# A change to a kernel

A Trainium2 kernel in raw Bass. Each change is traced through the code before it is run; then its result is given, and at the end why.

## The kernel

This version passes the check below. Parts that the changes do not touch are left out, as marked.

~~~python
import concourse.bass as bass
from concourse import mybir
F32 = mybir.dt.float32
BF16 = mybir.dt.bfloat16
F32R = mybir.dt.float32r
U32 = mybir.dt.uint32
ALU = mybir.AluOpType
ACT = mybir.ActivationFunctionType
AX = mybir.AxisListType.X
P = 128
C = 256
CT = C // P
NB, T = 4, 256
TOK = NB * T
TT = TOK // P
HALF = 512
NH = TOK // HALF
# ... lines 18 to 23 stand in the diff
    return slice(h * HALF, (h + 1) * HALF)
def tile(i, n=P):
    return slice(i * n, (i + 1) * n)
def flat(a):
    return a.rearrange("p a b -> p (a b)")
class Steps:
    def __init__(self, nc, name):
        self.sem, self.n = nc.alloc_semaphore(name), 0
# ... lines 32 to 34 left out
class Signal:
    def __init__(self, sem, base=0):
        self.sem, self.base, self.total = sem, base, base
    def up(self, n=1):
        self.total += n
        return self.sem
    def at(self, n):
        return self.sem, self.base + n
class Kernel:
    def __init__(self, nc, d, out):
        self.nc, self.d, self.out = nc, d, out
        self.base = (nc.sbuf_base + 63) // 64 * 64
        self.signals, self.spare, self.kept = {}, [], set()
        self.v_steps, self.a_steps = Steps(nc, "vector_steps"), Steps(nc, "scalar_steps")
        self.fences = nc.alloc_semaphore("stage_fence")
        self.pairs = [nc.alloc_psum_tensor(f"bank{i}", [P, 2, 512], F32) for i in range(4)]
        self.banks = [self.pairs[i // 2][:, i % 2, :] for i in range(8)]
        b = self.buf
        self.XT, self.XC = b("residual", [P, CT, TOK]), b("conditioned", [P, CT, TOK])
# ... lines 54 to 60 left out
        self.factors = [b(f"factor{i}", [P, CT, TOK]) for i in range(3)]
        self.low = self.base
        self.kv, self.kvg = b("side", [P, CT, TOK]), b("side_gain", [P, CT, TOK])
        self.ek, self.ekv = b("ek", [P, CT, TOK]), b("ekv", [P, CT, TOK])
        first = self.base
        self.m_cond = b("cond", [P, NB, d["cond"].shape[1]])
        self.at(first)
        self.euk_at = self.base
        self.euk = b("wkv_euk", [P, TOK])
        self.nf, self.df = b("wkv_nf", [P, TOK]), b("wkv_df", [P, TOK])
        self.backward_at = self.base
# ... lines 72 to 77 stand in the diff
            size *= n
        a = self.nc.alloc_sbuf_tensor_at(name, shape, dt, offset=self.base)
        self.base += (size + 31) // 32 * 32
        return a
    def at(self, base):
        self.base = base
# ... lines 84 to 96 left out
        at = self.d["vec_offsets"][name] + n
# ... lines 98 to 109 left out
    last = None
    for n, (lhs, rhs) in enumerate(pairs):
        last = e.matmul(out, lhs, rhs, start=start and n == 0, stop=stop and n == len(pairs) - 1, skip_group_check=True)
# ... lines 113 to 117 left out
    for at, (l, ct) in enumerate(jobs):
# ... lines 119 to 163 left out
def wkv_finish(k, e, job):
# ... lines 165 to 168 left out
    e.tensor_tensor(k.factors[SLOT[l]][:, ct, :], k.nb[j % 2][:, :], k.db[j % 2][:, :], ALU.mult).then_inc(k["factor_ready"].up(), 1)
# ... lines 170 to 188 left out
def condition_scalar(k, e, l):
# ... lines 190 to 200 stand in the diff
    signal, count = ready
    e.wait_ge(*signal.at(count))
    e.activation(sq[:, :, half(h)], src[:, :, half(h)], ACT.Square).then_inc(k["squares"].up(), 1)
def norm_root(k, e, n, h, rs, eps, bank):
    e.wait_ge(*k["square_sums"].at(2 * n + h + 1))
    e.activation(rs[:, half(h)], bank[:, :], ACT.Ln, scale=1.0 / C, bias=k.eps_col(eps)).then_inc(k.a_steps.sem, 1)
# ... lines 207 to 211 left out
        last = e.scalar_tensor_tensor(dst[:, ct, half(h)], src[:, ct, half(h)], k.vcol(wname, ct), rs[:, half(h)], ALU.mult, ALU.mult)
# ... lines 213 to 257 left out
def first_scans(k, e, q, x, before, behind, done):
    h, ct = q // 2, q % 2
    for i in range(2):
        b, o = 2 * h + i, ct * HALF + i * T
        dec, xs = k.decay[:, 0, ct, b:b + 1], x[:, ct, b * T:(b + 1) * T]
        e.tensor_tensor_scan(before[:, o + 1:o + T], xs[:, 0:T - 1], dec.to_broadcast([P, T - 1]), 0.0, ALU.add, ALU.mult).then_inc(done.up(), 1)
        e.tensor_tensor_scan(behind[:, o:o + T][:, ::-1], dec.to_broadcast([P, T]), xs[:, ::-1], 0.0, ALU.mult, ALU.add).then_inc(done.up(), 1)
# ... lines 265 to 288 left out
    e.tensor_tensor(k.XC[:, :, half(h)], k.XC[:, :, half(h)], k.factors[0][:, :, half(h)], ALU.mult).then_inc(k["conditioned"].up(), 1)
# ... lines 290 to 434 left out
def linear_vector(k, e):
    m, banks = k.linear, k.banks
# ... lines 437 to 507 left out
# ... lines 508 to 513 stand in the diff
def linear_apply(k, e, h):
# ... lines 515 to 517 left out
        last = e.scalar_tensor_tensor(m.o[:, c, half(h)], m.o[:, c, half(h)], m.w12[:, c:c + 1], m.rs[:, half(h)], ALU.mult, ALU.mult)
# ... lines 519 to 556 left out
    m, banks = k.linear, k.banks
# ... lines 558 to 597 left out
    m, t, tt = k.linear, n // 4 % 2, 4 * (n // 8) + n % 4
    if n:
        e.wait_ge(*k["l0_values_out"].at(n))
    mm(e, k.banks[7][:, tile(n % 2)], [(m.sq[:, c, tile(tt)], m.wqkv[:, c, 2 * C + t * P:2 * C + (t + 1) * P]) for c in range(CT)]).then_inc(k["l0_values"].up(), 1)
# ... lines 602 to 613 left out
def linear_tensor(k, e):
    m, banks = k.linear, k.banks
# ... lines 616 to 634 left out
    for n in range(m.UNITS + 1):
# ... lines 636 to 693 left out
        if n < m.UNITS and n % 2 == 0:
# ... lines 695 to 697 left out
            e.matmul(banks[1][:, P:2 * P], m.kt[s % 2][:, :], m.values(n), start=True, stop=True, skip_group_check=True).then_inc(k["l0_state"].up(), 1)
    e.wait_ge(*k["l0_masked"].at(m.UNITS))
    for c, a in enumerate((m.kb[0], m.qs[0])):
        e.wait_ge(*k["l0_squares"].at(c + 1))
        last = e.matmul(banks[2][:, :], m.wsq[:, c, :], a[:, :], start=c == 0, stop=c == CT - 1, skip_group_check=True)
    last.then_inc(k["square_sums"].up(), 1)
# ... lines 704 to 715 stand in the diff
        last = e.transpose(k.banks[6 + tt // 4][0:n, tile(tt % 4)], src[:, tt, :], k.ident[:, :])
        if tt % 4 == 3:
            last.then_inc(done.up(), 1)
def rows_vector(k, e, n, dst, done):
    for h in range(NH):
        e.wait_ge(*done.at(h + 1))
        e.tensor_copy(dst[0:n, half(h)], k.banks[6 + h][0:n, :]).then_inc(k.v_steps.sem, 1)
        last = k.v_tick()
    return last
def pick_top(k, e, scores, taken, hot, revi, tmp, n, after):
# ... lines 726 to 737 left out
    e.tensor_tensor(hot, hot, revi, ALU.mult).then_inc(k.v_steps.sem, 1)
# ... lines 739 to 741 left out
    e.tensor_tensor(hot, revi, bc(mx), ALU.is_equal).then_inc(k.v_steps.sem, 1)
    return k.v_tick()
class Top1:
    E, F = 8, 512
# ... lines 746 to 748 left out
    def __init__(self, k):
        k.at(k.high)
        b, E, F, FT = k.buf, self.E, self.F, self.FT
# ... lines 752 to 758 stand in the diff
        self.gate, self.pos = b("m0_gate", [P, TT]), b("m0_pos", [P, TT])
# ... lines 760 to 772 left out
    def slots(self):
        return self.const[:, 0:self.BLOCKS]
    def row(self):
        return self.const[:, self.BLOCKS:self.BLOCKS + 1]
    def resets(self):
# ... lines 778 to 788 stand in the diff
    e.dma_start(m.sorted.rearrange("(s p) c -> p s c", p=P), m.zero[:, :].unsqueeze(1).to_broadcast([P, m.BLOCKS, C])).then_inc(k["m0_cleared"].up(16), 16)
    e.wait_ge(*k["m0_scattered"].at(16 * TT))
    for i in range(3):
        s = slice(5 * i, 5 * i + 5)
        e.dma_start(m.xst[:, s, :], m.sorted[5 * i * P:5 * (i + 1) * P, :].rearrange("(s p) c -> p s c", p=P)).then_inc(k[f"load_m0_x{i}"].up(16), 16)
    for s in range(m.BLOCKS):
        e.wait_ge(*k["m0_out"].at(s + 1))
        e.dma_start(m.results[s * P:(s + 1) * P, :], m.o[s % m.NX][:, :]).then_inc(k[f"store_m0_{s % m.NX}"].up(16), 16)
def top1_places(k, e):
    m, banks, E = k.top1, k.banks, k.top1.E
# ... lines 799 to 808 left out
    e.tensor_tensor_scan(flat(m.cum[:, :, :]), m.resets(), flat(m.tot[:, :, :]), 0.0, ALU.mult, ALU.add).then_inc(st, 1)
# ... lines 810 to 838 left out
def top1_shared_product(k, e, n):
    s = k.top1.s[n % 4][:, :]
    e.wait_ge(*k["m0_shared_gate"].at(n + 1))
    e.tensor_tensor(s, s, k.banks[5 + 2 * (n % 2)][:, :], ALU.mult).then_inc(k["m0_shared_product"].up(), 1)
def top1_shared_add(k, e, part):
    for c in range(CT):
        for h in range(NH):
            o = k.XT[:, c, half(h)]
            e.wait_ge(*k["m0_shared_down"].at(4 * part + 4))
# ... lines 848 to 854 stand in the diff
    e.tensor_reduce(m.gate[:, :], m.lg[:, :, :], AX, ALU.max).then_inc(k["m0_best"].up(), 1)
    n = pick_top(k, e, m.lg[:, :, :], None, m.hot[:, :, :], m.revi[:, :, :], m.tmp, m.E, k.v_steps.n)
# ... lines 857 to 873 left out
    run_out(background)
    arrive(k, e)
    for h in range(NH):
        for c in range(CT):
# ... lines 878 to 883 stand in the diff
        e.wait_ge(*k["m0_shared_down"].at(n - 3))
    e.activation(k.top1.s[n % 4][:, :], k.banks[4 + 2 * (n % 2)][:, :], ACT.Silu).then_inc(k["m0_shared_gate"].up(), 1)
def top1_scalar(k, e):
    m, banks = k.top1, k.banks
# ... lines 888 to 890 left out
    for tt in range(TT):
# ... lines 892 to 897 left out
    def x_out(s):
# ... lines 899 to 901 left out
        e.copy(flat(m.xs[s % 2][:, :, :]), banks[0][:, 0:C]).then_inc(k["m0_xs"].up(), 1)
    x_out(0)
    for s in range(m.BLOCKS + 2):
# ... lines 905 to 917 left out
        if 0 <= o < m.BLOCKS:
# ... lines 919 to 921 left out
            e.copy(flat(m.ht[o % 2][:, :, :]), banks[1][:, :]).then_inc(k["m0_ht"].up(), 1)
# ... lines 923 to 930 left out
def top1_pool(k, e):
# ... lines 932 to 936 left out
    for tt in range(TT):
# ... lines 938 to 940 left out
        at = bass.IndirectOffsetOnAxis(ap=m.row_at[:, s:s + 1], axis=0)
# ... lines 942 to 949 left out
    for tt in range(TT):
# ... lines 951 to 962 stand in the diff
    e.wait_ge(*k["load_m0_shared"].at(32))
    e.wait_ge(*k["m0_x_ready"].at(TT))
    def shared(n, last):
        if n < last:
# ... lines 967 to 971 left out
            f, x = n // 2, [k.XC[:, c, half(n % 2)] for c in range(CT)]
# ... lines 973 to 975 left out
        if o >= last - 4:
            e.wait_ge(*k["m0_shared_product"].at(o + 1))
            for c in range(CT):
                done = mm(e, banks[c * NH + o % 2][:, :], [(m.sd[:, o // 2, tile(c)], m.s[o % 4][:, :])], start=o % 4 < 2, stop=o % 4 >= 2)
            done.then_inc(k["m0_shared_down"].up(), 1)
# ... lines 981 to 1029 left out
class Banded:
# ... lines 1031 to 1036 left out
    def __init__(self, k):
# ... lines 1038 to 1054 left out
        low = k.base
# ... lines 1056 to 1093 left out
def banded_blocks(k, e, n, queries, done):
# ... lines 1095 to 1100 left out
    e.tensor_tensor(m.qb[hh][:, 8 * g:8 * g + 8, :].rearrange("p w (h q) -> p w h q", q=m.Q), src, own, ALU.mult).then_inc(done.up(), 1)
def banded_add(k, e, h, c, bank):
# ... lines 1103 to 1106 left out
    e.tensor_tensor(o, o, bank[:, :], ALU.add).then_inc(added.up(), 1)
def banded_vector(k, e):
    m, banks = k.banded, k.banks
# ... lines 1110 to 1114 left out
    for h in range(NH):
        e.wait_ge(*k["b_mean"].at(h + 1))
        mean = m.rs[:, half(h)].unsqueeze(1).to_broadcast([P, CT, HALF])
        e.tensor_tensor(m.xn[:, :, half(h)], k.XC[:, :, half(h)], mean, ALU.subtract).then_inc(k["b_centred"].up(), 1)
# ... lines 1119 to 1127 left out
    for n in range(m.GROUPS + 1):
# ... lines 1129 to 1145 left out
            e.tensor_tensor(s, s, wide(2, o), ALU.mult).then_inc(k["b_normal"].up(), 1)
# ... lines 1147 to 1152 stand in the diff
    m = k.banded
    kw = m.kw[n % 2][:, :, :].rearrange("p (b w) s -> p b w s", b=2)
    src = bank[:, :].rearrange("p (b w q) -> p b w q", b=2, q=m.Q)
# ... lines 1156 to 1162 left out
def banded_queries(k, e, n, bank):
# ... lines 1164 to 1167 left out
    e.copy(m.qs[:, :], bank[:, :]).then_inc(k["b_queries"].up(), 1)
def banded_scalar(k, e):
    m, banks = k.banded, k.banks
# ... lines 1171 to 1180 left out
    for tt in range(TT):
# ... lines 1182 to 1184 left out
    for n in range(m.GROUPS + 2):
        o = n - 2
        if o >= 0:
# ... lines 1188 to 1190 left out
            e.copy(flat(m.pt[o % 2][:, :, :]), banks[2][:, :]).then_inc(k["b_turned_out"].up(), 1)
# ... lines 1192 to 1225 left out
        e.tensor_tensor(k.XT[:, :, half(h)], k.XT[:, :, half(h)], k.XC[:, :, half(h)], ALU.add).then_inc(k["b_residual"].up(), 1)
# ... lines 1227 to 1230 left out
def banded_tensor(k, e):
    m, banks = k.banded, k.banks
# ... lines 1233 to 1247 left out
    for tt in range(TT):
# ... lines 1249 to 1259 left out
    for n in range(m.GROUPS + 2):
# ... lines 1261 to 1298 left out
        if o >= 0:
# ... lines 1300 to 1309 left out
            for w in range(8):
                i, j = w % 2, w // 2
                rows = slice(64 * i, 64 * i + 64)
                last = e.matmul(out[:, i, tile(j)], m.vw[rows, 16 * h + 4 * g + j, tile(hh)], m.pt[o % 2][rows, j, :], start=True, stop=True, skip_group_check=True)
# ... lines 1314 to 1317 left out
class Lora:
    E, F = 8, 896
    FT = F // P
# ... lines 1321 to 1334 stand in the diff
        after = k.base
# ... lines 1336 to 1344 left out
    def order(self):
        out = []
        for ft in range(self.FT + 1):
            if ft < self.FT:
                out.append((ft, 0))
# ... lines 1350 to 1359 stand in the diff
    for a, name in ((m.w1, "r_w1"), (m.w3, "r_w3"), (m.b1, "r_b1"), (m.b3, "r_b3"), (m.a2, "r_a2"), (m.b2, "r_b2"), (m.w2, "r_w2")):
        e.dma_start(a[:, :, :], d[name]).then_inc(k["load_r"].up(16), 16)
def lora_vector(k, e):
    m, banks, E = k.lora, k.banks, k.lora.E
    def bc(a, n=E):
        return a.unsqueeze(2).to_broadcast([P, TT, n])
    def settled():
# ... lines 1367 to 1373 stand in the diff
    e.tensor_tensor(pr, pr, bc(st[:, 0, :]), ALU.subtract).then_inc(k["r_shifted"].up(), 1)
    e.wait_ge(*k["r_exp"].at(1))
    e.tensor_reduce(st[:, 0, :], pr, AX, ALU.add).then_inc(k.v_steps.sem, 1)
# ... lines 1377 to 1379 left out
    e.tensor_tensor(pr, pr, bc(st[:, 0, :]), ALU.mult).then_inc(k.v_steps.sem, 1)
# ... lines 1381 to 1385 left out
    for i in range(2):
        e.tensor_tensor(m.tmp[:, 1, :, 0:8], pr, hot[:, :, 8 * i:8 * i + 8], ALU.mult).then_inc(k.v_steps.sem, 1)
# ... lines 1388 to 1400 left out
    for h in range(NH):
# ... lines 1402 to 1431 left out
# ... lines 1432 to 1437 stand in the diff
def lora_scalar(k, e):
    m, banks = k.lora, k.banks
    e.wait_ge(*k["r_shifted"].at(1))
    e.activation(m.pr[:, :, :], m.pr[:, :, :], ACT.Exp).then_inc(k["r_exp"].up(), 1)
# ... lines 1442 to 1463 left out
def lora_pool(k, e):
    m = k.lora
    for h in range(NH):
        at = {u: n for n, u in enumerate(m.order())}
# ... lines 1468 to 1472 left out
# ... lines 1473 to 1479 stand in the diff
    e.wait_ge(*k["load_r_first"].at(64))
    units = m.order()
    at = {u: n for n, u in enumerate(units)}
    for h in range(NH):
# ... lines 1484 to 1487 left out
        for c in range(CT):
# ... lines 1489 to 1492 left out
            for j, w in enumerate((m.a1, m.a3)):
# ... lines 1494 to 1497 left out
                mm(e, banks[4 + j][:, :], [(w[:, x, tile(c)], k.XC[:, x, half(h)]) for x in range(CT)]).then_inc(k["r_low"].up(), 1)
# ... lines 1499 to 1501 left out
        def low(ft, i):
# ... lines 1503 to 1549 left out
        self.end = k.base
# ... lines 1551 to 1654 left out
def grouped_vector(k, e):
# ... lines 1656 to 1659 left out
    for n in range(m.PASSES):
        new, now, old = grouped_pieces(m, n)
        for s in range(m.UNITS):
# ... lines 1663 to 1665 left out
            if s in (6, 7) and old is not None:
# ... lines 1667 to 1672 stand in the diff
            if s == 0 and now is not None:
# ... lines 1674 to 1813 left out
def grouped_project(k, e, f, j):
# ... lines 1815 to 1818 left out
    bank = grouped_free(k, e, f, j)
    mm(e, bank[:, :], [(m.wqk[:, c, hd * D:(hd + 1) * D], k.XC[:, c, half(f % 2)]) for c in range(CT)]).then_inc(k["g_projected"].up(), 1)
def grouped_project_gate(k, e, f, i):
    m, D = k.grouped, k.grouped.D
    e.wait_ge(*k["load_g_gv"].at(16 * (f // 2 + 1)))
    bank = grouped_free(k, e, f, 5 + i)
# ... lines 1825 to 1833 left out
        at = (f % 2) * 4 + x
        last = mm(e, k.banks[7][:, tile(x)], [(k.XC[:, c, tile(at)], m.wgv[:, c, m.R * D:(m.R + 1) * D]) for c in range(CT)])
# ... lines 1836 to 1842 left out
def grouped_scores(k, e, a, u):
# ... lines 1844 to 1846 left out
    bank = k.banks[3 + n % 2]
# ... lines 1848 to 1858 left out
        last = e.transpose(k.banks[5][:, tile(hd)], m.pp[4 * b + hd][:, tile(j)], k.ident[:, :])
# ... lines 1860 to 1906 left out
class Quantised:
    I = 704
    OT = 2 * 704 // P
    IT = 6
    ROWS = OT + CT
    CHUNKS = [(0, 512), (512, 512), (1024, 2 * 704 - 1024)]
    def __init__(self, k):
        b, I, IT, ROWS = k.buf, self.I, self.IT, self.ROWS
        k.at(k.high)
        self.w1f, self.inv, self.w2f = b("q_w1f", [P, CT, 2 * I]), b("q_inv", [P, ROWS * P]), b("q_w2f", [P, IT, C])
        k.at(k.grouped.end)
        self.ws = b("q_ws", [P, 2, ROWS])
        low = k.base
        self.raw = [b(f"q_raw{i}", [P, 4 * C]) for i in range(2)]
        k.at(low)
        self.w1t, self.w2t = b("q_w1t", [P, CT, 2 * I], BF16), b("q_w2t", [P, IT, C], BF16)
        self.kept = k.nc.dram_tensor("q_scales", [2, ROWS * P], F32).ap()
        k.at(k.high)
        self.sb, self.st = b("q_sb", [P, ROWS * P]), b("q_st", [P, 4, 16])
        self.xt, self.xb = [b(f"q_x{i}", [P, C]) for i in range(2)], [b(f"q_xb{i}", [P, C], BF16) for i in range(2)]
        self.xqt = [b(f"q_xqt{i}", [P, CT, P], BF16) for i in range(2)]
        self.tmp, self.g = [b(f"q_t{i}", [P, I]) for i in range(2)], [b(f"q_g{i}", [P, 2 * I]) for i in range(2)]
        self.hb, self.hqt = [b(f"q_hb{i}", [P, I], BF16) for i in range(2)], [b(f"q_hqt{i}", [P, IT, P], BF16) for i in range(2)]
        self.ob = [b(f"q_ob{i}", [P, C]) for i in range(2)]
# ... lines 1931 to 1970 left out
def quantise(k, e, st, src, c, done):
# ... lines 1972 to 1979 left out
    e.tensor_scalar(src, src, ROUND + 127.0, ROUND - 127.0, ALU.min, ALU.max).then_inc(done.up(), 1)
def quantised_vector(k, e):
    m, banks, I = k.quantised, k.banks, k.quantised.I
    e.wait_ge(*k["load_q_scales"].at(16))
    for n in range(TT + 7):
        tt = n - 7
# ... lines 1986 to 1991 stand in the diff
            if tt % 4 == 3:
                e.drain().then_inc(k["residual"].up(), 1)
        tt = n - 6
# ... lines 1995 to 2000 left out
        tt = n - 4
# ... lines 2002 to 2008 left out
        tt = n - 3
# ... lines 2010 to 2014 left out
        tt = n - 1
# ... lines 2016 to 2018 left out
def quantised_scalar(k, e):
    m, banks, I = k.quantised, k.banks, k.quantised.I
    pb = [banks[5][:, :].bitcast(BF16), banks[6][:, :].bitcast(BF16)]
    for n in range(TT + 6):
        tt = n - 5
        if 0 <= tt < TT:
# ... lines 2025 to 2028 left out
            e.copy(flat(m.hqt[i][:, 0:m.IT - 1, :]), pb[1][:, 0:(m.IT - 1) * P]).then_inc(k["q_ht_out"].up(), 1)
            e.copy(m.hqt[i][0:64, m.IT - 1, :], pb[1][0:64, (m.IT - 1) * P:m.IT * P]).then_inc(k["q_ht_out"].up(), 1)
        tt = n - 2
        if 0 <= tt < TT:
# ... lines 2033 to 2036 left out
            e.copy(flat(m.xqt[i][:, :, :]), pb[0][:, 0:C]).then_inc(k["q_xt_out"].up(), 1)
        tt = n
# ... lines 2039 to 2043 left out
        tt = n - 4
# ... lines 2045 to 2049 left out
        tt = n - 3
# ... lines 2051 to 2056 left out
        tt = n - 1
# ... lines 2058 to 2063 left out
    m, banks, I = k.quantised, k.banks, k.quantised.I
    pb = [banks[5][:, :].bitcast(BF16), banks[6][:, :].bitcast(BF16)]
    for n in range(TT + 7):
        tt = n - 6
# ... lines 2068 to 2074 left out
        tt = n - 5
# ... lines 2076 to 2084 left out
        tt = n
# ... lines 2086 to 2093 left out
        tt = n - 2
# ... lines 2095 to 2101 left out
        tt = n - 5
# ... lines 2103 to 2109 left out
        tt = n - 2
# ... lines 2111 to 2118 left out
class Selective:
    EI, N, ET = 512, 16, 4
    NP = 8
    NBU = 4
    JOBS = [(h, et, np) for h in range(NH) for et in range(4) for np in range(8)]
    def __init__(self, k):
        b, ET, N, EI = k.buf, self.ET, self.N, self.EI
        k.at(k.low)
        self.win, self.wsk, self.wout = b("s_win", [P, CT, EI]), b("s_wsk", [P, CT, EI]), b("s_wout", [P, ET, C])
        self.wd1, self.wd2, self.wbc = b("s_wd1", [P, ET, P]), b("s_wd2", [P, 1, EI]), b("s_wbc", [P, ET, 2 * N])
        self.an = b("s_an", [P, ET, N])
        self.u, self.dl, self.du, self.sp = [b(n, [P, ET, TOK]) for n in ("s_u", "s_dl", "s_du", "s_sp")]
        self.y, self.sk = self.dl, self.sp
        self.bc3, self.pick3 = b("s_bc3", [6 * N, TOK], BF16), b("s_pick3", [6 * N, 2 * N], BF16)
        self.rs, self.r1 = b("s_rs", [P, TOK]), b("s_r1", [P, TOK])
        self.rest = [b(f"s_rest{i}", [2 * N, HALF]) for i in range(2)]
        self.middle = [b(f"s_middle{i}", [2 * N, HALF], BF16) for i in range(2)]
        low = k.base
        self.sq = b("s_sq", [P, CT, TOK])
        self.up = [[b(f"s_up{h}{et}", [P, 2, T + 3]) for et in range(ET)] for h in range(NH)]
        k.at(low)
# ... lines 2140 to 2145 stand in the diff
    for a, name in ((m.wd1, "s_wd1"), (m.wd2, "s_wd2"), (m.an, "s_alog"), (m.wbc, "s_wbc"), (m.wsk, "s_wskip"), (m.wout, "s_wout")):
        e.dma_start(a[:, :, :], d[name]).then_inc(k["load_s"].up(16), 16)
def selective_conv(k, e, h, et):
    m = k.selective
    up, n = m.up[h][et], 4 * (4 * h + et)
# ... lines 2151 to 2157 left out
def selective_rows(k, e, h):
    m, N = k.selective, k.selective.N
    bank, rest, middle = k.banks[4 + 2 * h][0:2 * N, :], m.rest[h][:, :], m.middle[h][:, :]
    e.wait_ge(*k["s_bc"].at(h + 1))
    e.wait_ge(*k["s_picks"].at(3))
    e.tensor_copy(m.bc3[0:2 * N, half(h)], bank).then_inc(k.v_steps.sem, 1)
    e.wait_ge(k.v_steps.sem, k.v_tick())
    e.tensor_tensor(rest, bank, m.bc3[0:2 * N, half(h)], ALU.subtract).then_inc(k.v_steps.sem, 1)
# ... lines 2166 to 2172 left out
def selective_positive(k, e, h, et):
    m = k.selective
    bank = k.banks[5 - et % 2 if h else et]
    e.wait_ge(*k["s_abs"].at(4 * h + et + 1))
    e.tensor_scalar(m.dl[:, et, half(h)], bank[:, :], k.vcol("s_bd2", et), 0.0, ALU.add, ALU.max).then_inc(k["s_positive"].up(), 1)
# ... lines 2178 to 2193 left out
def selective_vector(k, e):
    m, banks, N, ET = k.selective, k.banks, k.selective.N, k.selective.ET
# ... lines 2196 to 2222 left out
    last = len(m.JOBS)
    for n in range(last + 1):
        if n < last:
# ... lines 2226 to 2228 left out
            e.tensor_tensor_scan(b, flat(k.pairs[n % 2][:, :, :]), b, 0.0, ALU.mult, ALU.add).then_inc(k["s_scanned"].up(), 1)
# ... lines 2230 to 2240 left out
        if n >= 1:
# ... lines 2242 to 2244 left out
            e.tensor_tensor(b, b, flat(k.pairs[2][:, :, :]), ALU.mult).then_inc(k["s_weighted"].up(), 1)
# ... lines 2246 to 2252 left out
            selective_add(k, e, 0, (n - 42) // 4)
# ... lines 2254 to 2259 stand in the diff
    m, banks, ET = k.selective, k.banks, k.selective.ET
    norm_scalar(k, e, 3, k.XC, m.sq, m.rs, 1e-5, (k["conditioned"], 12))
# ... lines 2262 to 2364 left out
def selective_tensor(k, e):
    m, banks, ET, N = k.selective, k.banks, k.selective.ET, k.selective.N
# ... lines 2367 to 2380 left out
    def low(h):
# ... lines 2382 to 2420 left out
    last = len(m.JOBS)
# ... lines 2422 to 2476 left out
class Top4:
    E, I, K = 16, 176, 4
    Q = E * I // P
    SI = 2 * I
# ... lines 2481 to 2490 stand in the diff
        self.tmp, self.st, self.middle = b("e_tmp", [P, 2, TT, 16]), b("e_st", [P, TT]), b("e_middle", [E, TOK], BF16)
        self.wgu, self.wd = [b(f"e_wgu{j}", [P, CT, 2, P]) for j in range(4)], [b(f"e_wd{j}", [P, C]) for j in range(4)]
        self.wsp = [[b(f"e_wsp{j}{i}", [P, CT, 2, P], F32R) for i in range(2)] for j in range(2)]
        self.wdsp = [[b(f"e_wdsp{j}{i}", [P, C], F32R) for i in range(2)] for j in range(4)]
        self.xs = [b(f"e_xs{i}", [P, CT, TOK], F32R) for i in range(2)]
        self.sel, self.selb = [b(f"e_sel{j}", [96, P]) for j in range(4)], [b(f"e_selb{j}", [96, P], BF16) for j in range(2)]
        self.cf = [b(f"e_cf{j}", [P, HALF]) for j in range(4)]
        self.s = [b(f"e_s{i}", [P, HALF]) for i in range(4)]
# ... lines 2499 to 2511 stand in the diff
            e.wait_ge(*k["e_picked"].at(q - 3))
            e.wait_ge(*k["e_weights_low"].at(2 * (q - 4) + 2))
        e.dma_start(m.wgu[j][:, :, :, :], d["e_gu"][q // 2, q % 2]).then_inc(k[f"load_e_weights{j}"].up(16), 16)
        e.dma_start(m.wd[j][:, :], d["e_down"][q // 2, q % 2]).then_inc(k[f"load_e_weights{j}"].up(16), 16)
        e.dma_start(m.sel[j][:, :], d["e_sel"][q // 2, q % 2]).then_inc(k[f"load_e_weights{j}"].up(16), 16)
def top4_loaded(k, e, q):
    e.wait_ge(*k[f"load_e_weights{q % 4}"].at(48 * (q // 4 + 1)))
def top4_pick(k, e, q):
    m = k.top4
# ... lines 2521 to 2531 left out
def top4_vector(k, e):
    m, banks, E = k.top4, k.banks, k.top4.E
    pr, bi, hot, tk, st = m.pr[:, :, :], m.bi[:, :, :], m.hot[:, :, :], m.tk[:, :, :], m.st
# ... lines 2535 to 2540 left out
    for h in range(NH):
# ... lines 2542 to 2548 stand in the diff
    e.wait_ge(*k["e_abs"].at(1))
    e.tensor_reduce(st[:, :], pr, AX, ALU.max).then_inc(k.v_steps.sem, 1)
    settled()
    e.tensor_tensor(pr, pr, bc(st[:, :]), ALU.subtract).then_inc(k["e_shifted"].up(), 1)
    e.wait_ge(*k["e_exp"].at(1))
    e.tensor_reduce(st[:, :], pr, AX, ALU.add).then_inc(k.v_steps.sem, 1)
# ... lines 2555 to 2557 left out
    e.tensor_tensor(pr, pr, bc(st[:, :]), ALU.mult).then_inc(k.v_steps.sem, 1)
    settled()
    e.tensor_tensor(bi, pr, rowb(1), ALU.add).then_inc(k.v_steps.sem, 1)
# ... lines 2561 to 2567 left out
    e.tensor_tensor(pr, pr, rowb(0), ALU.mult).then_inc(k.v_steps.sem, 1)
    settled()
    e.scalar_tensor_tensor(pr, pr, 1.0, tk, ALU.add, ALU.mult).then_inc(k["e_coefficients"].up(), 1)
# ... lines 2571 to 2615 left out
def top4_scalar(k, e):
    m, banks, E = k.top4, k.banks, k.top4.E
    pr = m.pr[:, :, :]
    for h in range(NH):
        conditioned(k, e, 7, h)
        e.copy(m.xs[0][:, :, half(h)], k.XC[:, :, half(h)]).then_inc(k["e_x_high"].up(), 1)
    e.wait_ge(*k["e_logits_out"].at(1))
    e.activation(pr, m.lg[:, :, 0:E], ACT.Silu).then_inc(k["e_silu"].up(), 1)
    e.wait_ge(*k["e_raw"].at(1))
    e.activation(pr, pr, ACT.Abs).then_inc(k["e_abs"].up(), 1)
    e.wait_ge(*k["e_shifted"].at(1))
    e.activation(pr, pr, ACT.Exp).then_inc(k["e_exp"].up(), 1)
# ... lines 2628 to 2655 left out
def top4_pool(k, e):
    m = k.top4
# ... lines 2658 to 2662 left out
        e.tensor_tensor(m.wdsp[q % 4][1][:, :], m.wd[q % 4][:, :], m.wdsp[q % 4][0][:, :], ALU.subtract).then_inc(k["e_weights_low"].up(), 1)
# ... lines 2664 to 2670 stand in the diff
        if 0 <= x < m.UNITS - m.SHARED:
# ... lines 2672 to 2676 left out
    for n in range(m.UNITS + 2):
# ... lines 2678 to 2696 left out
        if n == 3:
# ... lines 2698 to 2702 left out
            e.wait_ge(*k["e_logits_out"].at(1))
# ... lines 2704 to 2722 left out
def build_program(nc, d, out):
# ... lines 2724 to 2740 stand in the diff
    linear_vector(k, vector)
# ... lines 2742 to 2745 left out
    top1_sync(k, sync)
    top1_tensor(k, tensor)
    top1_vector(k, vector)
    top1_scalar(k, scalar)
# ... lines 2750 to 2755 stand in the diff
    banded_scalar(k, scalar)
# ... lines 2757 to 2759 left out
    lora_sync(k, sync)
# ... lines 2761 to 2775 left out
    quantised_scalar(k, scalar)
# ... lines 2777 to 2782 stand in the diff
    selective_pool(k, pool)
    meet(7)
    k.retire("s_")
    top4_sync(k, sync)
# ... lines 2787 to 2862 left out
    ofs, at = {}, 0
# ... lines 2864 to 2930 left out
~~~

## The check

Each version is built for the chip and then run in the instruction-level simulator with its race detector on. The run must end, and the outputs must be finite and agree with the reference within bounds. A version can fail by a data race, a semaphore race, a deadlock, NaN or inf, wrong values, a read of memory that it has not written, or a refusal by the build. The simulator fills memory that was never written with NaN and refuses most reads of bytes that still belong to an earlier tile.

## Change 1, to the kernel above

~~~diff
--- before.py
+++ after.py
@@ -18,6 +18,7 @@
 NCOND = 8
 ROUND = 1.5 * 2.0 ** 23
 BIG = 1e30
+SBUF = 229344
 EPS = {2.0 ** -23: 0, 1e-6: 1, 1e-5: 2, 1.0: 3, -ROUND: 4, 2.0 ** -23 * 1e-6: 5}
 SLOT = (0, 1, 0, 1, 0, 1, 2, 0)
 def half(h):
@@ -72,6 +73,7 @@
         self.nb = [b(f"wkv_nb{i}", [P, TOK]) for i in range(2)]
         self.db = [b(f"wkv_db{i}", [P, TOK]) for i in range(2)]
         self.high = self.base
+        self.ahead = SBUF - 4 * (CT + TT) * 8
     def buf(self, name, shape, dt=F32):
         size = 4 if dt in (F32, F32R, U32) else 2
         for n in shape[1:]:
@@ -190,11 +192,10 @@
     for h in range(NH):
         e.wait_ge(*k["residual"].at(2 * l + h - 1))
         e.activation(k.XC[:, :, half(h)], k.XT[:, :, half(h)], ACT.Sigmoid).then_inc(k["sigmoid"].up(), 1)
-def condition_vector(k, e, l):
+def condition_vector(k, e, l, h):
     e.wait_ge(*k["factor_ready"].at(2 * l))
-    for h in range(NH):
-        e.wait_ge(*k["sigmoid"].at(2 * l + h + 1))
-        e.tensor_tensor(k.XC[:, :, half(h)], k.XC[:, :, half(h)], k.factors[SLOT[l]][:, :, half(h)], ALU.mult).then_inc(k["conditioned"].up(), 1)
+    e.wait_ge(*k["sigmoid"].at(2 * l + h + 1))
+    e.tensor_tensor(k.XC[:, :, half(h)], k.XC[:, :, half(h)], k.factors[SLOT[l]][:, :, half(h)], ALU.mult).then_inc(k["conditioned"].up(), 1)
 def conditioned(k, e, l, h):
     e.wait_ge(*k["conditioned"].at(2 * l + h + 1))
 def norm_square(k, e, src, sq, h, ready):
@@ -508,6 +509,7 @@
     run_out(background)
     linear_apply(k, e, 1)
     arrive(k, e)
+    condition_vector(k, e, 1, 0)
     for ct in range(CT):
         e.wait_ge(*k["l0_projected"].at(3 + ct))
         add_residual(k, e, 1, ct, banks[3 + ct])
@@ -704,12 +706,12 @@
     e.wait_ge(*k["normed"].at(4))
     for ct in range(CT):
         mm(e, banks[3 + ct][:, :], [(m.wp[:, c, tile(ct)], m.o[:, c, half(1)]) for c in range(CT)]).then_inc(k["l0_projected"].up(), 1)
-def token_logits_tensor(k, e, l, w, n, done):
+def token_logits_tensor(k, e, l, w, n, bank, done):
     for tt in range(TT):
         if tt % 4 == 0:
             conditioned(k, e, l, tt // 4)
         for c in range(CT):
-            last = e.matmul(k.banks[0][:, tt * n:(tt + 1) * n], k.XC[:, c, tile(tt)], w[:, c, :], start=tt == 0 and c == 0, stop=c == CT - 1, skip_group_check=True)
+            last = e.matmul(bank[:, tt * n:(tt + 1) * n], k.XC[:, c, tile(tt)], w[:, c, :], start=tt == 0 and c == 0, stop=c == CT - 1, skip_group_check=True)
     last.then_inc(done.up(), 1)
 def rows_tensor(k, e, src, n, done):
     for tt in range(TT):
@@ -752,7 +754,10 @@
         k.software("m0_scattered", "m0_fetched0", "m0_fetched1", *[f"load_m0_up{i}" for i in range(self.NG)], *[f"load_m0_down{i}" for i in range(self.ND)])
         self.sorted = k.nc.dram_tensor("m0_sorted", [self.BLOCKS * P, C], F32).ap()
         self.results = k.nc.dram_tensor("m0_results", [self.BLOCKS * P, C], F32).ap()
+        low = k.base
+        k.at(k.ahead)
         self.wr, self.revi = b("m0_wr", [P, CT, E]), b("m0_revi", [P, TT, E])
+        k.at(low)
         self.const = b("m0_const", [P, self.BLOCKS + 1 + 64 + P])
         self.sg, self.sd = b("m0_sg", [P, CT, 2 * F]), b("m0_sd", [P, FT, C])
         self.lg, self.hot, self.tmp = b("m0_lg", [P, TT, E]), b("m0_hot", [P, TT, E]), b("m0_tmp", [P, 2, TT, 16])
@@ -778,11 +783,13 @@
         return self.const[:, self.BLOCKS + 1:self.BLOCKS + 65]
     def before(self):
         return self.const[:, self.BLOCKS + 65:]
-def top1_sync(k, e):
+def top1_ahead_sync(k, e):
     m, d = k.top1, k.d
     e.dma_start(m.wr[:, :, :], d["m0_router"]).then_inc(k["load_m0_router"].up(16), 16)
     e.dma_start(m.revi[:, :, :], d["revi8"]).then_inc(k["load_m0_router"].up(16), 16)
-    e.dma_start(m.const[:, :], d["m0_const"]).then_inc(k["load_m0_router"].up(16), 16)
+def top1_sync(k, e):
+    m, d = k.top1, k.d
+    e.dma_start(m.const[:, :], d["m0_const"]).then_inc(k["load_m0_const"].up(16), 16)
     e.dma_start(m.sg[:, :, :], d["m0_shared_gu"]).then_inc(k["load_m0_shared"].up(16), 16)
     e.dma_start(m.sd[:, :, :], d["m0_shared_down"]).then_inc(k["load_m0_shared"].up(16), 16)
     e.wait_ge(*k["m0_zeroed"].at(1))
@@ -848,7 +855,8 @@
             e.tensor_tensor(o, o, k.banks[c * NH + h][:, :], ALU.add).then_inc(k["m0_shared_added"].up(), 1)
 def top1_vector(k, e):
     m, banks = k.top1, k.banks
-    e.wait_ge(*k["load_m0_router"].at(48))
+    e.wait_ge(*k["load_m0_router"].at(32))
+    e.wait_ge(*k["load_m0_const"].at(16))
     e.wait_ge(*k["m0_logits"].at(1))
     e.tensor_copy(flat(m.lg[:, :, :]), banks[0][:, 0:TT * m.E]).then_inc(k["m0_logits_out"].up(), 1)
     e.wait_ge(*k["m0_logits_out"].at(1))
@@ -878,6 +886,7 @@
             e.wait_ge(*k["m0_back"].at(2 * h + c + 1))
             e.wait_ge(*k["m0_shared_added"].at(8))
             add_residual(k, e, h, c, banks[4 + 2 * h + c])
+    condition_vector(k, e, 2, 0)
 def top1_shared_silu(k, e, n):
     e.wait_ge(*k["m0_shared_up"].at(n + 1))
     if n >= 4:
@@ -951,12 +960,13 @@
         e.indirect_dma_start(m.back[:, tt, :], None, m.results, bass.IndirectOffsetOnAxis(ap=m.pos_at[:, tt:tt + 1], axis=0)).then_inc(k[f"m0_fetched{tt // 4}"].up(16), 16)
 def top1_tensor(k, e):
     m, banks, F = k.top1, k.banks, k.top1.F
-    e.wait_ge(*k["load_m0_router"].at(48))
-    token_logits_tensor(k, e, 1, m.wr, m.E, k["m0_logits"])
+    e.wait_ge(*k["load_m0_router"].at(32))
+    token_logits_tensor(k, e, 1, m.wr, m.E, banks[0], k["m0_logits"])
     for tt in range(TT):
         for c in range(CT):
             last = e.transpose(banks[1 + tt // 2][:, tt % 2 * C + c * P:tt % 2 * C + (c + 1) * P], k.XC[:, c, tile(tt)], k.ident[:, :])
         last.then_inc(k["m0_turned"].up(), 1)
+    e.wait_ge(*k["load_m0_const"].at(16))
     e.wait_ge(*k["m0_hot"].at(1))
     for bank, w in ((banks[6], m.before()), (banks[7], k.ones[:, :])):
         mm(e, bank[:, 0:TT * m.E], [(w, flat(m.hot[:, :, :]))]).then_inc(k["m0_ranks"].up(), 1)
@@ -1147,6 +1157,7 @@
         if n in (12, 14):
             banded_add(k, e, 0, (n - 12) // 2, banks[3])
     arrive(k, e)
+    condition_vector(k, e, 3, 0)
     for c in range(CT):
         banded_add(k, e, 1, c, banks[c])
 def banded_keys(k, e, n, bank):
@@ -1321,14 +1332,17 @@
     def __init__(self, k):
         k.at(k.high)
         b, E, F, FT = k.buf, self.E, self.F, self.FT
-        self.wr = b("r_wr", [P, CT, E])
+        low = k.base
+        k.at(k.ahead)
+        self.wr, self.revi = b("r_wr", [P, CT, E]), b("r_revi", [P, TT, E])
+        k.at(low)
         self.w1, self.w3, self.w2 = b("r_w1", [P, CT, F]), b("r_w3", [P, CT, F]), b("r_w2", [P, FT, C])
         self.b1, self.b3, self.a2, self.b2 = b("r_b1", [P, CT, F]), b("r_b3", [P, CT, F]), b("r_a2", [P, FT, C]), b("r_b2", [P, CT, C])
         self.rows = b("r_rows", [18, TOK])
         self.a1, self.a3 = b("r_a1", [P, CT, C]), b("r_a3", [P, CT, C])
         self.sel, self.selx = b("r_sel", [18, 2, P]), b("r_selx", [18, 2, CT, P])
         low = k.base
-        self.revi, self.pr = b("r_revi", [P, TT, E]), b("r_pr", [P, TT, E])
+        self.pr = b("r_pr", [P, TT, E])
         self.hot, self.tmp = b("r_hot", [P, TT, 18]), b("r_tmp", [P, 2, TT, 16])
         self.st = b("r_st", [P, 4, TT])
         k.at(low)
@@ -1350,10 +1364,12 @@
             if ft > 0:
                 out.append((ft - 1, 1))
         return out
-def lora_sync(k, e):
+def lora_ahead_sync(k, e):
     m, d = k.lora, k.d
     e.dma_start(m.wr[:, :, :], d["r_router"]).then_inc(k["load_r_router"].up(16), 16)
     e.dma_start(m.revi[:, :, :], d["revi8"]).then_inc(k["load_r_router"].up(16), 16)
+def lora_sync(k, e):
+    m, d = k.lora, k.d
     for a, name in ((m.a1, "r_a1"), (m.a3, "r_a3"), (m.sel, "r_sel")):
         e.dma_start(a[:, :, :], d[name]).then_inc(k["load_r_first"].up(16), 16)
     e.dma_start(m.selx[:, :, :, :], d["r_selx"]).then_inc(k["load_r_first"].up(16), 16)
@@ -1367,7 +1383,7 @@
         e.wait_ge(k.v_steps.sem, k.v_tick())
     pr, st, hot = m.pr[:, :, :], m.st, m.hot
     e.wait_ge(*k["r_logits"].at(1))
-    e.tensor_copy(flat(pr), banks[0][:, 0:TT * E]).then_inc(k.v_steps.sem, 1)
+    e.tensor_copy(flat(pr), banks[6][:, 0:TT * E]).then_inc(k.v_steps.sem, 1)
     settled()
     e.tensor_reduce(st[:, 0, :], pr, AX, ALU.max).then_inc(k.v_steps.sem, 1)
     settled()
@@ -1432,6 +1448,7 @@
         run_out(background)
         if h:
             arrive(k, e)
+            condition_vector(k, e, 4, 0)
         for c in range(CT):
             e.wait_ge(*k["r_down"].at(2 * h + c + 1))
             add_residual(k, e, h, c, banks[4 + c])
@@ -1473,7 +1490,7 @@
 def lora_tensor(k, e):
     m, banks, FT = k.lora, k.banks, k.lora.FT
     e.wait_ge(*k["load_r_router"].at(32))
-    token_logits_tensor(k, e, 3, m.wr, m.E, k["r_logits"])
+    token_logits_tensor(k, e, 3, m.wr, m.E, banks[6], k["r_logits"])
     e.wait_ge(*k["r_hot"].at(2))
     rows_tensor(k, e, m.hot, 18, k["r_rows_turned"])
     e.wait_ge(*k["r_rows_ready"].at(1))
@@ -1667,6 +1684,7 @@
                 if n == m.PASSES - 1 and s == 6:
                     run_out(background)
                     arrive(k, e)
+                    condition_vector(k, e, 5, 0)
                 grouped_add(k, e, old, s - 6)
             if s == 0 and now is not None:
                 grouped_rope(k, e, now, 1)
@@ -1986,6 +2004,7 @@
         if 0 <= tt < TT:
             if tt == TT - 1:
                 arrive(k, e)
+                condition_vector(k, e, 6, 0)
             o = k.XT[:, :, tile(tt)]
             e.wait_ge(*k["q_back"].at(tt + 1))
             e.tensor_tensor(o, o, banks[3][:, 0:C].rearrange("p (c t) -> p c t", c=CT), ALU.add).then_inc(k["q_added"].up(), 1)
@@ -2140,6 +2159,7 @@
         self.rep = b("s_rep", [P, N, HALF])
         k.at(max(k.base, low + 2 * 4 * TOK + 8 * 2080))
         self.bu = [b(f"s_bu{i}", [P, 2, HALF]) for i in range(self.NBU)]
+        self.end = k.base
 def selective_sync(k, e):
     m, d = k.selective, k.d
     e.dma_start(m.win[:, :, :], d["s_win"]).then_inc(k["load_s_in"].up(16), 16)
@@ -2254,6 +2274,7 @@
     selective_output(k, e, 7)
     selective_gate(k, e, 7)
     arrive(k, e)
+    condition_vector(k, e, 7, 0)
     for ct in range(CT):
         selective_add(k, e, 1, ct)
 def selective_scalar(k, e):
@@ -2481,10 +2502,11 @@
     SHARED = 3 * NH
     UNITS = SHARED + Q * NH
     def __init__(self, k):
-        k.at(k.low)
+        k.at(k.selective.end)
         b, E = k.buf, self.E
         self.wr, self.srow, self.revi = b("e_wr", [P, CT, 2 * E]), b("e_row", [P, 2, E]), b("e_revi", [P, TT, E])
         self.sg, self.sd = b("e_sg", [P, CT, 2 * self.SI]), b("e_sd", [P, 3, C])
+        k.at(k.low)
         self.rows, self.rows3 = b("e_rows", [E, TOK]), b("e_rows3", [96, TOK], BF16)
         self.lg = b("e_lg", [P, TT, 2 * E])
         self.pr, self.bi, self.hot, self.tk = [b(n, [P, TT, E]) for n in ("e_pr", "e_bi", "e_hot", "e_tk")]
@@ -2499,13 +2521,15 @@
         self.h = [[b(f"e_h{i}{j}", [P, HALF], F32R) for j in range(2)] for i in range(4)]
     def shared_rows(self, n):
         return min(P, self.SI - (n // NH) * P)
-def top4_sync(k, e):
+def top4_ahead_sync(k, e):
     m, d = k.top4, k.d
     e.dma_start(m.wr[:, :, :], d["e_router"]).then_inc(k["load_e_router"].up(16), 16)
     e.dma_start(m.srow[:, :, :], d["e_extra"].partition_broadcast(P)).then_inc(k["load_e_router"].up(16), 16)
     e.dma_start(m.revi[:, :, :], d["revi16"]).then_inc(k["load_e_router"].up(16), 16)
     e.dma_start(m.sg[:, :, :], d["e_shared_gu"]).then_inc(k["load_e_shared"].up(16), 16)
     e.dma_start(m.sd[:, :, :], d["e_shared_down"]).then_inc(k["load_e_shared"].up(16), 16)
+def top4_sync(k, e):
+    m, d = k.top4, k.d
     for q in range(m.Q):
         j = q % 4
         if q >= 4:
@@ -2542,7 +2566,7 @@
         e.wait_ge(*k["e_x_high"].at(h + 1))
         e.tensor_tensor(m.xs[1][:, :, half(h)], k.XC[:, :, half(h)], m.xs[0][:, :, half(h)], ALU.subtract).then_inc(k["e_x_low"].up(), 1)
     e.wait_ge(*k["e_logits"].at(1))
-    e.tensor_copy(flat(m.lg[:, :, :]), banks[0][:, 0:TT * 2 * E]).then_inc(k["e_logits_out"].up(), 1)
+    e.tensor_copy(flat(m.lg[:, :, :]), banks[1][:, 0:TT * 2 * E]).then_inc(k["e_logits_out"].up(), 1)
     e.wait_ge(*k["e_logits_out"].at(1))
     e.wait_ge(*k["e_silu"].at(1))
     e.tensor_tensor(pr, pr, m.lg[:, :, E:2 * E], ALU.mult).then_inc(k["e_raw"].up(), 1)
@@ -2664,7 +2688,7 @@
 def top4_tensor(k, e):
     m, banks = k.top4, k.banks
     e.wait_ge(*k["load_e_router"].at(48))
-    token_logits_tensor(k, e, 7, m.wr, 2 * m.E, k["e_logits"])
+    token_logits_tensor(k, e, 7, m.wr, 2 * m.E, banks[1], k["e_logits"])
     e.wait_ge(*k["load_e_shared"].at(32))
     def spread(n):
         x = n - m.SHARED
@@ -2724,17 +2748,19 @@
     k = Kernel(nc, d, out)
     k.linear, k.top1, k.banded, k.lora = Linear(k), Top1(k), Banded(k), Lora(k)
     k.grouped = Grouped(k)
-    k.quantised, k.selective, k.top4 = Quantised(k), Selective(k), Top4(k)
+    k.quantised, k.selective = Quantised(k), Selective(k)
+    k.top4 = Top4(k)
     sync, tensor, vector, scalar, pool = nc.sync, nc.tensor, nc.vector, nc.scalar, nc.gpsimd
     def meet(n):
         arrive(k, tensor)
         arrive(k, pool)
         arrive(k, scalar)
         condition_scalar(k, scalar, n)
-        condition_vector(k, vector, n)
+        condition_vector(k, vector, n, 1)
         for e in (tensor, vector, scalar, pool, sync):
             leave(k, e, n)
     start_sync(k, sync)
+    top1_ahead_sync(k, sync)
     start_vector(k, vector)
     start_scalar(k, scalar)
     linear_tensor(k, tensor)
@@ -2750,6 +2776,7 @@
     top1_pool(k, pool)
     meet(2)
     k.retire("m0_")
+    lora_ahead_sync(k, sync)
     banded_sync(k, sync)
     banded_tensor(k, tensor)
     banded_vector(k, vector)
@@ -2777,6 +2804,7 @@
     meet(6)
     k.retire("q_")
     selective_sync(k, sync)
+    top4_ahead_sync(k, sync)
     selective_tensor(k, tensor)
     selective_vector(k, vector)
     selective_scalar(k, scalar)
~~~

### Trace

1. Hunks in order.
- `SBUF = 229344` and `self.ahead = SBUF - 4 * (CT + TT) * 8` are new.
- `condition_vector` takes one half. Half 0 goes into the vector code of stages 0 to 6; half 1 stays in `meet`.
- `token_logits_tensor` takes a bank: 0 for top1, 6 for lora, 1 for top4. The lora and top4 copies follow.
- `m0_wr`, `m0_revi`, `r_wr`, `r_revi` move to `k.ahead`.
- `m0_const` loads on a new signal `load_m0_const`; the router count falls from 48 to 32.
- `Top4` places `wr, srow, revi, sg, sd` at `selective.end` and the rest at `k.low`.
- Three `*_ahead_sync` functions issue loads one stage or more early.

2. Space at `k.ahead`. 4 * (2 + 8) * 8 = 320, so `ahead` = 229024, a multiple of 32. `wr` is 2 * 8 * 4 = 64 bytes and `revi` is 8 * 8 * 4 = 256, ending at 229344. The Trainium skill's SBUF page gives 224 KiB active per partition, 229376 bytes, so 32 bytes remain. The page also counts a 16 KiB descriptor scratch; the kernel starts at `nc.sbuf_base`, and the printed lines do not place the scratch. Nothing shown refuses this.

3. Who else holds 229024 to 229344 while it is loaded? `top1_ahead_sync` runs during linear and `lora_ahead_sync` during banded. The ends of `Linear` and `Banded` are in lines left out. Between the two users, `lora_ahead_sync` comes after `meet(2)`, whose loop includes `leave(k, e, n)` for sync. Top1's reads of `m.wr` and `m.revi` precede the arrivals of tensor and vector, so the reuse is behind the fence.

4. `Top4` at `selective.end`, relative to `k.low`. Weights and `an` take 17152; `u, dl, du, sp` take 65536, giving 82688; `bc3` and `pick3` give 84800; `rs, r1` give 92992; `rest` and `middle` give 99136. Then `rep` is 32768, against 8192 + 8 * 2080 = 24832 in the max, giving 131904; four `bu` of 4096 give 148288. The early tensors add 256 + 128 + 512 + 5632 + 3072 = 9600, giving 157888. Below `low` lie at least 40960 bytes of `XT`, `XC` and factors. About 30 KB is left for the unseen small constants and what lies below `nc.sbuf_base`.

Does the rest of `Top4` climb into the early loads? Rows to `middle` make 12320; `wgu, wd` 24608; `wsp` 32800; `wdsp` 40992; `xs` 57376; `sel, selb` 59936; `cf` 68128; `s` 76320; `h` 92704. That is under 148288, so there is no overlap. The loads come after `meet(6)`, so quantised's arrivals cover its SBUF; its one late vector add reads `XT` and a bank.

5. Signal counts. `load_m0_router` totals 32, and both printed waits say `.at(32)`. `load_m0_const` totals 16. The tensor engine waits for it before `m.before()`, the vector engine before `top1_places` reads `resets()`. A wait for 48 in the unseen scalar or pool lines would hang; none is printed. The `load_e_router` waits remain 48 and `load_e_shared` 32. `k.retire` is unseen: the early names begin `load_m0_`, `load_r_`, `load_e_`, and differ from the printed prefixes retired while they are live (`m0_` is retired after its stage).

6. Can the new half 0 product deadlock? For l = 1, `condition_vector(k, e, 1, 0)` waits `factor_ready` at 2, after `run_out(background)`, and `sigmoid` at 3. The scalar engine supplies 3 after `residual` at 2 * 1 + 0 - 1 = 1, half 0 of stage 0. Only half 1 remains, `l0_projected` at 3 and 4. Sigmoid of half 1 waits `residual` 2, which follows on the vector queue. No cycle.

For l = 3, `residual` 5 comes from `banded_add(k, e, 0, ...)` at n = 12 and 14. For l = 4 the call stands under `if h:`, so half 0's adds have been issued and 7 is reachable. For l = 6 the call is at tt = 7, while 11 was raised at tt = 3 by `e.drain()`. At n = 14 only tt = n - 7 is in range, so later scalar work has no vector producer missing. For l = 7, 13 comes from `selective_add(k, e, 0, ...)` in the loop. For l = 5 the last pass adds `old`; the piece order is unseen, though the `arrive` there fits a half 1 tail.

7. Order of `conditioned`. Stage 0 raises 2; then (l, 0) and (l, 1) are both on the vector queue in order, raising 2l + 1 and 2l + 2. `conditioned(l, h)` waits for 2l + h + 1, so names and values match. The product touches the same `XC` half that the sigmoid has already overwritten, so it exposes no new reader of old `XC`.

8. The real exposure: tensor work of the next stage can now start on half 0 while the vector engine still reads banks for the half 1 residual. The PSUM page makes a write and a read of one bank by two engines a collision.
- Top1: adds read `banks[3 + ct]`, 3 and 4. Logits tiles 0 to 3 write bank 0; tile 4 waits `conditioned(1, 1)`, queued after those adds. The transposes follow it.
- Banded: `condition_vector(k, e, 2, 0)` stands after all adds from banks 4 to 7, so the old order holds.
- Lora: adds read `banks[c]`, 0 and 1; logits now write bank 6. The vector copy reads `banks[6]`, and `rows_tensor` overwrites bank 6 only after `r_hot` at 2, downstream of that copy.
- Top4: logits write bank 1, and the copy reads `banks[1]`. The banks of `selective_add` are unseen. The wait on `e_logits_out` in the tensor loop is printed, but the writes to bank 1 around it are not.

9. Stages with no logits gate. Grouped projects half 0 into `grouped_free(...)`, and lora's adds read banks 4 and 5; the bank choice is left out. Quantised may begin while `grouped_add` reads, and selective while `banks[3][:, 0:C]` is read; those first banks are left out too. No collision is shown, and the two banks that visibly had to move, lora's and top4's, were moved on both writer and reader sides.

10. Operands: the product is the same SBUF `tensor_tensor` on one half, and the logits stay fp32 in one bank. Lora uses 64 columns and top4 256, both within 512.

11. Weighing: counts, fences, overlap sums and the visible banks agree. The riskiest new access is the lora logits write during the banded adds, closed by `banks[6]` against `banks[c]`. What remains is a possible PSUM collision in grouped, quantised or selective, on unseen lines. The forecast is a pass, with a race as the likeliest alternative.

Verdict before the run: it passes the check (chance of passing: 69 in 100).

### Result

The version passed the check.

## Why change 1 passed

A near version failed with a data race:

~~~text
PsumBankConflict: PSUM bank conflict (core 0): PE WRITE(bank0) and the earlier DVE READ(bank0) both use PSUM bank 0, partitions 0-31, and nothing orders them: the earlier instruction is DVE instruction #454 and engine PE is only synchronized with DVE instructions through #453.
Prior Instruction I-3424 : DVE TensorTensor wait:S[b_residual]>=2 out=[dt.float32@residual_49_set+512:[[2048, 128], [1, 512]]] in=[dt.float32@residual_49_set+512:[[2048, 128], [1, 512]], dt.float32@bank0_set:[[1024, 128], [1, 512]]] op=AluOpType.add  update:S[l0_values]++1
[cut]
~~~

From that version to this one (the hunks that bear on the fault; 20 others are left out):

~~~diff
--- before.py
+++ after.py
@@ -705,10 +707,10 @@
     for ct in range(CT):
         mm(e, banks[3 + ct][:, :], [(m.wp[:, c, tile(ct)], m.o[:, c, half(1)]) for c in range(CT)]).then_inc(k["l0_projected"].up(), 1)
-def token_logits_tensor(k, e, l, w, n, done):
+def token_logits_tensor(k, e, l, w, n, bank, done):
     for tt in range(TT):
         if tt % 4 == 0:
             conditioned(k, e, l, tt // 4)
         for c in range(CT):
-            last = e.matmul(k.banks[0][:, tt * n:(tt + 1) * n], k.XC[:, c, tile(tt)], w[:, c, :], start=tt == 0 and c == 0, stop=c == CT - 1, skip_group_check=True)
+            last = e.matmul(bank[:, tt * n:(tt + 1) * n], k.XC[:, c, tile(tt)], w[:, c, :], start=tt == 0 and c == 0, stop=c == CT - 1, skip_group_check=True)
     last.then_inc(done.up(), 1)
 def rows_tensor(k, e, src, n, done):
@@ -1371,5 +1384,5 @@
     pr, st, hot = m.pr[:, :, :], m.st, m.hot
     e.wait_ge(*k["r_logits"].at(1))
-    e.tensor_copy(flat(pr), banks[0][:, 0:TT * E]).then_inc(k.v_steps.sem, 1)
+    e.tensor_copy(flat(pr), banks[6][:, 0:TT * E]).then_inc(k.v_steps.sem, 1)
     settled()
     e.tensor_reduce(st[:, 0, :], pr, AX, ALU.max).then_inc(k.v_steps.sem, 1)
@@ -1478,5 +1491,5 @@
     m, banks, FT = k.lora, k.banks, k.lora.FT
     e.wait_ge(*k["load_r_router"].at(32))
-    token_logits_tensor(k, e, 3, m.wr, m.E, k["r_logits"])
+    token_logits_tensor(k, e, 3, m.wr, m.E, banks[6], k["r_logits"])
     e.wait_ge(*k["r_hot"].at(2))
     rows_tensor(k, e, m.hot, 18, k["r_rows_turned"])
~~~

In every stage but top1, where the call stands after all the adds, the change lets half 0 of the next stage's conditioning finish before the last half 1 residual adds. `token_logits_tensor` waits only `conditioned(k, e, l, 0)` for its first four token tiles, so PE may write logits while DVE still reads the previous stage's banks.

The sharpest place is banded into lora. After `condition_vector(k, e, 3, 0)`, DVE runs `banded_add(k, e, 1, c, banks[c])`, reading banks 0 and 1. This version sends lora's logits to `banks[6]`, and the copy reads `banks[6]` too, so no bank is shared.

The near version still had `k.banks[0]` hard-wired. Its message names a DVE read of bank 0 adding into residual+512 (half 1, c = 0) after a wait on `b_residual`. PE was synchronized with DVE only through #453, likely the conditioning multiply, and the add is #454, right behind it.

The rule, from the PSUM page and the message, is that two engines may not use one bank in the same partitions unordered, and that the chip does not arbitrate. In the passing kernel before the change, `condition_vector` ran for both halves in `meet`, after the adds on the DVE queue. Top1's logits stay in `banks[0]`: the adds before them read banks 3 and 4.

The trace in hindsight. The cause was reached. Step 8 decided it, setting `banks[c]` of the banded adds against `banks[6]` of the logits; the near version's message names that add against a PE write of bank 0; the PE instruction itself is cut, but the logits were the write that the repair moved off bank 0. The sums of step 4 recount to 157888 and 92704, and step 2 to 229344.

Steps 3, 8 and 9 rested partly on left-out lines: the ends of `Linear` and `Banded`, the banks of `selective_add`, and the first banks of grouped, quantised and selective. The pass settles those for the simulator only. The doubt of step 5, an unseen wait for 48, is settled: such a wait would have hung.

To carry over. When a stage's first input is released before the previous stage's last PSUM reads, compare each bank the next stage writes under that early wait with each bank still read after the release.
